# Channel-to-partition mapping, DRAM scratch layout, group-indicator construction and DMA counts of a two-stage GroupNorm + convolution kernel

A Trainium2 kernel in raw Bass, reviewed for correctness before it was run.

## The reference

~~~python
import numpy as np
import jax
import jax.numpy as jnp
def _softmax(x, axis=-1):
    return jax.nn.softmax(x, axis=axis)
def _gelu(x):
    return jax.nn.gelu(x, approximate=True)
def _silu(x):
    return jax.nn.silu(x)
def _sigmoid(x):
    return jax.nn.sigmoid(x)
def _layernorm(x, axis=-1, eps=1e-5):
    m = jnp.mean(x, axis=axis, keepdims=True)
    v = jnp.var(x, axis=axis, keepdims=True)
    return (x - m) / jnp.sqrt(v + eps)
def _scatter_add(tgt, idx, src, axis=0):
    return tgt.at[idx].add(src)
def _segment_sum(src, seg, n):
    return jax.ops.segment_sum(src, seg, n)
kernel_name = 'mk_conv_preact_d2_conv_nchw512_6dc32e'
def setup_inputs(seed: int = 0):
    np.random.seed(seed)
    _w = jnp.asarray
    def _rec_inputs():
        import jax
        import jax.numpy as jnp
        _gk = jax.random.key(seed)
        x = -9.26e-05 + 0.9999 * jax.random.normal(jax.random.fold_in(_gk, 1), (32, 512, 48, 48), jnp.float32)
        return x
    x = _rec_inputs()
    def _L0_conv_setup():
        import jax, jax.numpy as jnp
        import numpy as np
        K = 3
        M = 4
        key = jax.random.key(seed)
        ks = jax.random.split(key, 10)
        N, C, H, W = (32, 512, 48, 48)
        Cm = C // M
        P = 512
        sc = 0.05
        x = jax.random.normal(ks[0], (N, C, H, W), jnp.float32)
        Wc = jax.random.normal(ks[1], (Cm, C), jnp.float32) * sc
        bc = jax.random.normal(ks[2], (Cm,), jnp.float32) * sc
        Wkk = jax.random.normal(ks[3], (K * K,), jnp.float32) * sc
        bkk = jax.random.normal(ks[4], (K * K,), jnp.float32) * sc
        Wck = jax.random.normal(ks[5], (Cm, 2), jnp.float32) * sc
        bck = jax.random.normal(ks[6], (Cm,), jnp.float32) * sc
        b_ad = jax.random.normal(ks[7], (Cm,), jnp.float32) * sc
        Wf = jax.random.normal(ks[8], (P, Cm), jnp.float32) * sc
        bf = jax.random.normal(ks[9], (P,), jnp.float32) * sc
        return {'x': x, 'Wc': Wc, 'bc': bc, 'Wkk': Wkk, 'bkk': bkk, 'Wck': Wck, 'bck': bck, 'b_ad': b_ad, 'Wf': Wf, 'bf': bf}
    _L0_conv_all = _L0_conv_setup()
    _L0_conv_in = {k: v for k, v in _L0_conv_all.items() if k in ('Wc', 'bc', 'Wkk', 'bkk', 'Wck', 'bck', 'b_ad', 'Wf', 'bf', )}
    del _L0_conv_all
    def _L1_conv_setup():
        import jax, jax.numpy as jnp
        import numpy as np
        key = jax.random.key(seed)
        k1, k2 = jax.random.split(key)
        B, Cin, Cout, K, H, W = (32, 16, 16, 3, 256, 256)
        x = jax.random.normal(k1, (1, B * Cin, H, W), dtype=jnp.float32)
        kernels = jax.random.normal(k2, (B * Cout, Cin, K, K), dtype=jnp.float32)
        return {'x': x, 'kernels': kernels, 'batch_size': B}
    _L1_conv_all = _L1_conv_setup()
    _L1_conv_in = {k: v for k, v in _L1_conv_all.items() if k in ('kernels', )}
    del _L1_conv_all
    return {
        "x": x,
        "L0_conv_Wc": _L0_conv_in["Wc"],
        "L0_conv_bc": _L0_conv_in["bc"],
        "L0_conv_Wkk": _L0_conv_in["Wkk"],
        "L0_conv_bkk": _L0_conv_in["bkk"],
        "L0_conv_Wck": _L0_conv_in["Wck"],
        "L0_conv_bck": _L0_conv_in["bck"],
        "L0_conv_b_ad": _L0_conv_in["b_ad"],
        "L0_conv_Wf": _L0_conv_in["Wf"],
        "L0_conv_bf": _L0_conv_in["bf"],
        "L1_conv_kernels": _L1_conv_in["kernels"],
    }
def reference(x, L0_conv_Wc, L0_conv_bc, L0_conv_Wkk, L0_conv_bkk, L0_conv_Wck, L0_conv_bck, L0_conv_b_ad, L0_conv_Wf, L0_conv_bf, L1_conv_kernels):
    import jax
    import jax.numpy as jnp
    def _L0_conv_ref(x, Wc, bc, Wkk, bkk, Wck, bck, b_ad, Wf, bf):
        import jax, jax.numpy as jnp
        import numpy as np
        K = 3
        M = 4
        N, C, H, W = x.shape
        Cm = Wc.shape[0]
        k = K
        pad = (k - 1) // 2
        f = jax.nn.relu(jnp.einsum('oc,nchw->nohw', Wc, x) + bc[None, :, None, None])
        gk1 = jax.nn.relu(jnp.mean(x, axis=(2, 3)) @ Wc.T + bc)
        g_kern = (gk1[:, :, None] * Wkk[None, None, :] + bkk[None, None, :]).reshape(N, Cm, k, k)
        xm = x.reshape(N, C, k, H // k, k, W // k).max(axis=(3, 5))
        sk = jax.nn.relu(jnp.einsum('oc,nckl->nokl', Wc, xm) + bc[None, :, None, None])
        gs = jnp.stack([g_kern, sk], axis=2)
        dynW = jax.nn.relu(jnp.einsum('oj,ncjkl->nockl', Wck, gs) + bck[None, :, None, None, None])
        def conv_one(fn, wn):
            return jax.lax.conv_general_dilated(fn[None], wn, window_strides=(1, 1), padding=[(pad, pad), (pad, pad)])[0]
        y = jax.vmap(conv_one)(f, dynW) + b_ad[None, :, None, None]
        out = jnp.einsum('oc,nchw->nohw', Wf, y) + bf[None, :, None, None]
        return out
    def _L1_conv_ref(x, kernels, batch_size):
        import jax, jax.numpy as jnp
        import numpy as np
        return jax.lax.conv_general_dilated(x, kernels, window_strides=(1, 1), padding='SAME', dimension_numbers=('NCHW', 'OIHW', 'NCHW'), feature_group_count=batch_size)
    def _gn(v, G=32, eps=1e-5):
        B_, C_, H_, W_ = v.shape
        g = v.reshape(B_, G, C_ // G, H_, W_)
        m = jnp.mean(g, axis=(2, 3, 4), keepdims=True)
        s = jnp.var(g, axis=(2, 3, 4), keepdims=True)
        return ((g - m) / jnp.sqrt(s + eps)).reshape(v.shape)
    def _ln_c(v, eps=1e-6):
        m = jnp.mean(v, axis=1, keepdims=True)
        s = jnp.var(v, axis=1, keepdims=True)
        return (v - m) / jnp.sqrt(s + eps)
    def _ln_t(v, eps=1e-5):
        m = jnp.mean(v, axis=-1, keepdims=True)
        s = jnp.var(v, axis=-1, keepdims=True)
        return (v - m) / jnp.sqrt(s + eps)
    def _to_tokens(v):
        B_, C_, H_, W_ = v.shape
        return v.reshape(B_, C_, H_ * W_).transpose(0, 2, 1)
    def _from_tokens(t, like):
        B_, C_, H_, W_ = like.shape
        return t.transpose(0, 2, 1).reshape(B_, C_, H_, W_)
    x = x + _L0_conv_ref(_gn(x), L0_conv_Wc, L0_conv_bc, L0_conv_Wkk, L0_conv_bkk, L0_conv_Wck, L0_conv_bck, L0_conv_b_ad, L0_conv_Wf, L0_conv_bf)
    x = x + _L1_conv_ref(_gn(x), L1_conv_kernels, 32)
    return x
_drawn_inputs = setup_inputs
def setup_inputs(seed=0):
    import zlib
    import numpy as np
    out = dict(_drawn_inputs(seed))
    spreads = {}
    factors = {'L0_conv_bc': 8.0,
     'L0_conv_Wkk': 64.0,
     'L0_conv_bkk': 27.782,
     'L0_conv_b_ad': 44.279,
     'L0_conv_bf': 24.515}
    for name, (base, spread) in spreads.items():
        noise = np.random.default_rng([zlib.crc32(name.encode()), seed]).standard_normal(out[name].shape)
        drawn = base * np.exp(spread * noise) if base else spread * noise
        out[name] = jnp.asarray(drawn.astype(out[name].dtype))
    for name, factor in factors.items():
        out[name] = (out[name] * factor).astype(out[name].dtype)
    return out
~~~

## The kernel before

This version passed the check below.

Parts that the change does not touch are left out, as marked.

~~~python
from contextlib import ExitStack
import concourse.bass as bass
from concourse import mybir
F32 = mybir.dt.float32
F32R = mybir.dt.float32r
F16 = mybir.dt.float16
ALU = mybir.AluOpType
ACT = mybir.ActivationFunctionType
AX = mybir.AxisListType
P = 128
N, C, H, W = 32, 512, 48, 48
Q = C // P
PX = H * W
CM = 128
TAPS = 9
GC = 16
GQ = P // GC
G = C // GC
OR_ = 6
IR = OR_ + 2
NB = H // OR_
M6 = OR_ * GC
BW = NB * W
SLOTS = H + 2
TILES = [(0, 10), (10, 10), (20, 10), (30, 10), (40, 8)]
NT = len(TILES)
X_TILES = ((0, 3), (3, NT))
MAXW = 480
UNITS = NT * Q
EPS = 1e-5
XSCALE = 256.0
WSCALE = 8192.0
XS_RING, HL_RING, U_RING = 5, 4, 2
C_BANKS = 3
C_AFTER = (2, 4, 6, 8)
D_FIRST = 13
EARLY = 3
LATE = {D_FIRST + 1: (0, 1), D_FIRST + 2: (2, 3)}
AT_X1_SUMS = D_FIRST + 2
AT_X1_MEANS = D_FIRST + 3
AT_SQUARES = (18, 20, 23, 26)
AT_X1_VARIANCES = 27
AT_SPREAD = AT_X1_VARIANCES + 1
AT_MEANS = D_FIRST + 4
AT_SUMS = (D_FIRST + 5, D_FIRST + 7)
AT_VARIANCES = D_FIRST + 6
AT_ROOT = D_FIRST + 9
AT_SCALED = D_FIRST + 9
AT_X_LOW = (28, 29, 30, 31)
AT_SCALES = 6
SQ_BLOCKS = ((0, 3), (3, 5), (5, 8))
SQUARES = Q * len(SQ_BLOCKS)
PREP_AT = (5, 6, 7, 8, 9, 11)
PREP_IN_B = (4, 2)
PREP_C = (0, 2, 3, 4, 3)
PREP_FIRST = (0, 0, 1, 2, 3)
DYN_LOW_AT = 10
CELL = 16
BANDS = H // CELL
BAND = CELL * W
PIECES = Q * BANDS
assert 2 * PIECES == len(PREP_AT) + sum(PREP_IN_B) + sum(PREP_C) == Q * sum(PREP_FIRST)
STAGES = 4
HALF = BAND // 2
def row_parts(r0, rows):
    out, r = [], r0
    while r < r0 + rows:
        e = min(r0 + rows, (r // OR_ + 1) * OR_)
        out.append((r, e - r))
        r = e
    return out
PARTS = [row_parts(r0, rows) for r0, rows in TILES]
PART_SUM = [sum(len(p) for p in PARTS[:t]) for t in range(NT + 1)]
X1_OPS = Q * PART_SUM[NT]
def x1_count(t, c):
    return Q * PART_SUM[t] + (c + 1) * len(PARTS[t])
def partition_of(p):
    return GC * {0: 6, 7: 7}.get(p, p - 1)
CONSTS = 13
K_PARTS = 3
T_SLOT = [0, 1, 0, 2]
def build(nc, x, wct, bc, wkk, bkk, wck, bck, b_ad, wft, bf, kt, out):
    x_d = x.rearrange("n (q p) h w -> n p q (h w)", q=Q)
    scratch = nc.dram_tensor("x1_rows", (N, C, SLOTS, W), F32, kind="Internal").ap()
    sc_w = scratch.rearrange("n (q p) s w -> n p q (s w)", q=Q)
    sc_r = scratch.rearrange("n (q j c) s w -> n q c j (s w)", q=Q, c=GC)
    with ExitStack() as ctx:
        def sb(name, shape, dt=F32):
            return ctx.enter_context(nc.sbuf_tensor(name, shape, dt))
        def bank(name):
            return ctx.enter_context(nc.psum_tensor(name, [P, 512], F32))
        def sem(name):
            return ctx.enter_context(nc.semaphore(name))
        xb = sb("xb", [P, Q, PX])
        x1b = sb("x1b", [P, Q, OR_, NB, W])
        mrow = sb("mrow", [P, Q, W])
        tb = sb("tb", [P, 3, GQ, NB, W])
        fh = sb("fh", [P, H + 2, W + 2], F32R)
        fl = sb("fl", [P, H + 2, W + 2], F32R)
        k_h = sb("k_h", [P, G, 3, M6], F16)
        k_l = sb("k_l", [P, G, 3, M6], F16)
        xs = sb("xs", [P, XS_RING, 2, MAXW], F32R)
        hl = sb("hl", [P, HL_RING, 2, NB, W + 2], F16)
        un = sb("un", [P, U_RING, NB, W])
        dynh = sb("dynh", [P, TAPS, CM], F32R)
        dynl = sb("dynl", [P, TAPS, CM], F32R)
        dtmp = sb("dtmp", [P, TAPS, CM])
        wc = sb("wc", [P, Q, CM])
        wch = sb("wch", [P, Q, CM], F32R)
        wcl = sb("wcl", [P, Q, CM], F32R)
        wfh = sb("wfh", [P, C], F32R)
        wfl = sb("wfl", [P, C], F32R)
        rows = sb("rows", [P, 3, CM])
        ind = sb("ind", [P, GQ, GC])
        ones = sb("ones", [P, P])
        bmat = sb("bmat", [P, CM], F32R)
        onesr = sb("onesr", [P, W], F32R)
        ind8 = sb("ind8", [P, GQ])
        bcc = sb("bcc", [P, 1])
        badc = sb("badc", [P, 1])
        bfc = sb("bfc", [P, Q])
        kk9 = sb("kk9", [P, 2, TAPS])
        eps = sb("eps", [P, 2])
# ... lines 124 to 136 left out
        vb = sb("vb", [P, 5, Q])
        spread = sb("spread", [P, 2, Q, GQ])
        vt = sb("vt", [P, 5, G])
        s_t = sb("s_t", [P, G])
# ... lines 141 to 145 left out
        const_in = sem("const_in")
        kt_in = sem("kt_in")
        x_first = [sem(f"x_first{c}") for c in range(Q)]
        x_in = [sem(f"x_in{i}") for i in range(2)]
        t_in = [sem(f"t_in{c}") for c in range(Q)]
        staged = [sem(f"staged{i}") for i in range(STAGES)]
        x1_out = sem("x1_out")
        stored = [sem(f"stored{c}") for c in range(Q)]
        pool_const = sem("pool_const")
        bands_zero = sem("bands_zero")
        k_scaled = sem("k_scaled")
        k_hi = sem("k_hi")
        k_lo = sem("k_lo")
        kmax_all = sem("kmax_all")
        kmax_part = sem("kmax_part")
        vec_const = sem("vec_const")
        dve_const = sem("dve_const")
        dve_prep = sem("dve_prep")
        dve_dyn = sem("dve_dyn")
# ... lines 165 to 198 left out
        out_done = sem("out_done")
        def f32(ap):
            return ap.bitcast(F32)
        wcs = dtmp[:, 0:Q, :]
# ... lines 203 to 208 left out
        def kernel_part(i):
            m = GQ * BW
            b = (2, 0, 1)[i]
            return stage_flat[:, b * m:(b + 1) * m], kh_flat[:, b * m:(b + 1) * m], kl_flat[:, b * m:(b + 1) * m]
        x_stage = stage_flat[:, 2 * GQ * BW:].rearrange("p (s m) -> p s m", s=STAGES)
        def t_slot(c):
            return tb[:, T_SLOT[c], :, :, :]
        def reached(eng, semaphore, value):
            if not isinstance(value, int) or value > 0:
                eng.wait_ge(semaphore, value)
# ... lines 219 to 222 left out
                step(n)
            step(N - 1, more=False)
        block = ctx.enter_context(nc.Block())
        @block.sync
        def _(sp):
            def load_x(n, part):
                t0, t1 = X_TILES[part]
                sp.wait_ge(x1_done, (n - 1) * X1_OPS + Q * PART_SUM[t1])
                lo, hi = TILES[t0][0] * W, (TILES[t1 - 1][0] + TILES[t1 - 1][1]) * W
                sp.dma_start(xb[:, :, lo:hi], x_d[n, :, :, lo:hi]).then_inc(x_in[part], 16)
            def stage_x(n, pieces):
                for i in pieces:
                    c, band = divmod(i, BANDS)
                    sp.wait_ge(prep_done, PIECES * n + i - STAGES + 1 if i >= STAGES else PIECES * n)
                    sp.dma_start(x_stage[:, i % STAGES, :], x_d[n, :, c, band * BAND:(band + 1) * BAND]).then_inc(staged[i % STAGES], 16)
            def write_x1(n):
                sp.wait_ge(x1_done, (n + 1) * X1_OPS)
                sp.wait_ge(mrow_done, n + 1)
                dst = sc_w[n]
                src = x1b[:, :, :, :, :].rearrange("p q k b w -> p q (k b w)")
                sp.dma_start(dst[:, :, 0:BW], src[:, :, 0:BW]).then_inc(x1_out, 16)
                sp.dma_start(dst[:, :, BW:BW + W], mrow[:, :, :]).then_inc(x1_out, 16)
                sp.dma_start(dst[:, :, BW + W:5 * BW + W], src[:, :, BW:5 * BW]).then_inc(x1_out, 16)
                sp.dma_start(dst[:, :, 5 * BW + W:5 * BW + 2 * W], mrow[:, :, :]).then_inc(x1_out, 16)
                sp.dma_start(dst[:, :, 5 * BW + 2 * W:], src[:, :, 5 * BW:]).then_inc(x1_out, 16)
            def load_t(n, c):
                if c == 0:
                    sp.wait_ge(x1_out, (n + 1) * 80)
                reached(sp, stored[{0: 2, 2: 0}.get(c, c)], (n + 1 if c == 2 else n) * 16)
                for p in range(IR):
                    at = {0: 5 * BW + W, 1: 0, 6: 5 * BW + 2 * W, 7: W}.get(p, (p - 1) * BW + W)
                    k = partition_of(p)
                    sp.dma_start(t_slot(c)[k:k + GC].rearrange("c j b w -> c j (b w)"),
                                 sc_r[n, c, :, :, at:at + BW]).then_inc(t_in[c], 16)
            def store(n, c):
                sp.wait_ge(out_done, n * G + (c + 1) * GQ)
                sp.dma_start(out[n, c], t_slot(c)[0:M6].rearrange("p j b w -> p (j b w)")).then_inc(stored[c], 16)
            def step(n, d=True, more=True):
                if more:
                    reached(sp, stored[3], (n - 1) * 16 if d else 0)
                    if not d:
                        sp.wait_ge(k_lo, 1)
                    stage_x(n + 1, range(STAGES + 2))
                if d:
                    store(n - 1, 0)
                    load_t(n - 1, 2)
                if more:
                    stage_x(n + 1, range(STAGES + 2, PIECES))
                    load_x(n + 1, 0)
                    sp.wait_ge(prep_done, PIECES * (n + 2))
                if d:
                    load_t(n - 1, 3)
# ... lines 275 to 278 left out
                    store(n - 1, 1)
                    store(n - 1, 2)
                if not d:
                    sp.wait_ge(k_lo, K_PARTS)
                load_t(n, 0)
                load_t(n, 1)
                if d:
                    store(n - 1, 3)
            for c in range(Q):
                sp.dma_start(xb[:, c, :], x_d[0, :, c, :]).then_inc(x_first[c], 16)
            for dst, src in ((wc[:, :, :], wct), (dtmp[:, 0:4, :].rearrange("p a b -> p (a b)"), wft),
                             (rows[:, 0, :], wck[0].partition_broadcast(P)), (rows[:, 1, :], wck[1].partition_broadcast(P)),
                             (rows[:, 2, :], bck.partition_broadcast(P)), (kk9[:, 0, :], wkk.partition_broadcast(P)),
                             (kk9[:, 1, :], bkk.partition_broadcast(P)), (bcc[:, :], bc.rearrange("(p a) -> p a", a=1)),
                             (badc[:, :], b_ad.rearrange("(p a) -> p a", a=1)), (bfc[:, :], bf),
                             (dtmp[0:1, Q, :], bc.rearrange("(a p) -> a p", a=1)),
                             (dtmp[32:33, Q, :], bc.rearrange("(a p) -> a p", a=1)), (kt_once, kt_flat)):
                sp.dma_start(dst, src).then_inc(const_in, 16)
            sp.wait_ge(bands_zero, 1)
            for p in range(IR):
                lo, hi = max(0, p - 2), min(OR_ - 1, p)
                k, at = partition_of(p), 2 - p + lo
                sp.dma_start(stage[k:k + GC, :, lo * GC:(hi + 1) * GC],
                             kt[:, :, at * GC:(at + hi - lo + 1) * GC]).then_inc(kt_in, 16)
            images(sp, step)
            load_t(N - 1, 3)
            store(N - 1, 0)
            load_t(N - 1, 2)
            store(N - 1, 1)
            store(N - 1, 2)
            store(N - 1, 3)
            for c in range(Q):
                sp.wait_ge(stored[c], N * 16)
        @block.gpsimd
        def _(pool):
            pool.memset(stage, 0.0).then_inc(bands_zero, 1)
            pool.memset(ind[:, :, :], 1.0 / GC).then_inc(pool_const, 1)
            pool.memset(ind8[:, :], 1.0).then_inc(pool_const, 1)
            pool.wait_ge(pool_const, 2)
            for n, (base, mult, step_) in enumerate(((0, 1, -GC), (GC - 1, -1, GC))):
                pool.affine_select(out=ind[:, :, :], in_=ind[:, :, :], compare_op=ALU.is_ge, fill=0.0, base=base,
                                   pattern=[[step_, GQ], [0, GC]], channel_multiplier=mult).then_inc(pool_const, 1)
                pool.affine_select(out=ind8[:, :], in_=ind8[:, :], compare_op=ALU.is_ge, fill=0.0, base=base,
                                   pattern=[[step_, GQ]], channel_multiplier=mult).then_inc(pool_const, 1)
                pool.wait_ge(pool_const, 4 + 2 * n)
            pool.wait_ge(kmax_part, 1)
            pool.partition_all_reduce(kout[:, 1:2], kout[:, 0:1], P, bass.bass_isa.ReduceOp.max).then_inc(kmax_all, 1)
            for i in range(K_PARTS):
                pool.wait_ge(k_hi, i + 1)
                scaled, high, low = kernel_part(i)
                pool.tensor_tensor(low, scaled, high, ALU.subtract).then_inc(k_lo, 1)
            def d_groups(n, groups):
                for g in groups:
                    pool.wait_ge(hl_hi, n * G + g + 1)
                    pool.tensor_tensor(hl[:, g % HL_RING, 1, :, 1:W + 1], un[:, g % U_RING], hl[:, g % HL_RING, 0, :, 1:W + 1],
                                       ALU.subtract).then_inc(hl_lo, 1)
            def step(n, d=True, more=True):
                if d:
                    d_groups(n - 1, range(G))
            images(pool, step)
            d_groups(N - 1, range(G))
        @block.scalar
        def _(act):
            def d_groups(n, groups):
                for g in groups:
                    if g % GQ == 0:
                        act.wait_ge(t_in[g // GQ], (n + 1) * 16 * IR)
                    if g == 0:
                        act.wait_ge(st_done, n + 1)
                    reached(act, hl_lo, n * G + g - U_RING + 1)
                    act.activation(un[:, g % U_RING], t_slot(g // GQ)[:, g % GQ], ACT.Identity,
                                   bias=b_t[:, g:g + 1], scale=s_t[:, g:g + 1]).then_inc(u_done, 1)
                    act.wait_ge(u_done, n * G + g + 1)
                    reached(act, d_mm, n * G + g - HL_RING + 1)
                    act.activation(hl[:, g % HL_RING, 0, :, 1:W + 1], un[:, g % U_RING], ACT.Copy).then_inc(hl_hi, 1)
            def f_high(n, t):
                r0, nr = TILES[t]
                act.wait_ge(a_mm, n * UNITS + Q * (t + 1))
                if t == 0:
                    reached(act, b_mm, n * NT)
                act.activation(fh[:, r0 + 1:r0 + 1 + nr, 1:W + 1], pac[t % 2][:, 0:nr * W].rearrange("p (r w) -> p r w", w=W),
                               ACT.Relu).then_inc(f_hi, 1)
            def a_phase(n, d):
                for t, (r0, nr) in enumerate(TILES):
                    for c in range(Q):
                        i = t * Q + c
                        if i == 0:
                            act.wait_ge(negm_done, n + 1)
                            reached(act, sq_done, n * SQUARES)
                        if not d and t == 0:
                            act.wait_ge(x_first[c], 16)
                        for part, (t0, _) in enumerate(X_TILES):
                            if d and c == 0 and t == t0:
                                act.wait_ge(x_in[part], n * 16)
                        reached(act, a_mm, n * UNITS + i - XS_RING + 1)
                        act.activation(xs[:, i % XS_RING, 0, 0:nr * W], xb[:, c, r0 * W:(r0 + nr) * W], ACT.Identity,
                                       bias=negm[:, c:c + 1]).then_inc(xs_hi, 1)
                    if t:
                        f_high(n, t - 1)
                    if d and t == 1:
                        root_second(n - 1)
                if d:
                    d_groups(n - 1, range(EARLY))
                f_high(n, NT - 1)
            def y_high(n, t):
                nr = TILES[t][1]
                act.wait_ge(b_mm, n * NT + t + 1)
                reached(act, c_mm, n * UNITS + Q * (t - 1) if t >= 2 else n * UNITS)
                act.activation(xs[:, t % 2, 0, 0:nr * W], pb[t % 2][:, 0:nr * W], ACT.Identity,
                               bias=badc[:, 0:1]).then_inc(y_hi, 1)
            def center(n):
                act.wait_ge(x1_done, n * X1_OPS + Q * PART_SUM[1])
                reached(act, var_done, n)
                act.activation(cen[:, :], sums[:, :, 0], ACT.Copy, scale=-1.0 / (OR_ * W)).then_inc(cen_done, 1)
            def square(n, i):
                part, c = divmod(i, Q)
# ... lines 395 to 401 left out
                act.activation(xs[:, 2:XS_RING].rearrange("p a b m -> p (a b m)")[:, 0:OR_ * m].rearrange("p (k m) -> p k m", k=OR_),
                               x1b[:, c, :, lo:hi, :].rearrange("p k b w -> p k (b w)"), ACT.Square, bias=cen[:, c:c + 1],
                               accum_out=m2[:, c, part:part + 1]).then_inc(sq_done, 1)
            def root_first(n):
                act.wait_ge(stat_mm, 3 * n + 2)
# ... lines 407 to 411 left out
            def kernels(i):
                if i == 0:
                    act.wait_ge(kt_in, IR * 16)
                    act.wait_ge(vec_const, 2)
                scaled, high, _ = kernel_part(i)
# ... lines 417 to 453 left out
        def _(vec):
# ... lines 455 to 463 left out
            def memsets():
                vec.memset(f32(fh[:, :, :]), 0.0)
                vec.memset(f32(fl[:, :, :]), 0.0)
                vec.memset(hl[:, :, :, :, :], 0.0)
                vec.memset(f32(onesr[:, :]), 1.0)
                vec.memset(ones[:, :], 1.0 / GC)
                vec.memset(f32(bmat[:, :]), 0.0)
                vec.memset(eps[:, 0:1], EPS)
                vec.memset(eps[:, 1:2], EPS / XSCALE ** 2).then_inc(vec_const, 1)
            def kernel_maximum():
                vec.wait_ge(const_in, CONSTS * 16)
                vec.tensor_reduce(kout[:, 0:1], kt_once, AX.X, ALU.max, apply_absolute_value=True).then_inc(kmax_part, 1)
            def constants():
                vec.wait_ge(vec_const, 1)
                wf32 = dtmp[:, 0:4, :].rearrange("p a b -> p (a b)")
                vec.tensor_copy(bmat[0:1, :], dtmp[0:1, Q, :])
                vec.tensor_copy(bmat[32:33, :], dtmp[32:33, Q, :])
                go_const(vec.tensor_copy(wfh[:, :], wf32))
                vec.tensor_tensor(wfl[:, :], wf32, f32(wfh[:, :]), ALU.subtract)
                go_const(vec.tensor_tensor(dtmp[32:33, Q + 1, :], dtmp[32:33, Q, :], f32(bmat[32:33, :]), ALU.subtract))
                go_const(vec.tensor_copy(bmat[32:33, :], dtmp[32:33, Q + 1, :]))
                vec.wait_ge(kmax_all, 1)
                go_const(vec.tensor_scalar(kout[:, 3:4], kout[:, 1:2], 1e-30, 1.0 / WSCALE, ALU.max, ALU.mult))
                go_const(vec.reciprocal(kout[:, 0:1], kout[:, 3:4]))
                vec.tensor_scalar(kout[:, 2:3], kout[:, 3:4], 1.0 / XSCALE, None, ALU.mult).then_inc(vec_const, 1)
            def inverse_root(out_, sd, half_v, go):
                go(vec.reciprocal(out_, sd))
                go(vec.tensor_tensor(sd, out_, out_, ALU.mult))
                go(vec.tensor_tensor(sd, sd, half_v, ALU.mult))
                return vec.scalar_tensor_tensor(out=out_, in0=sd, scalar=1.5, in1=out_, op0=ALU.add, op1=ALU.mult)
            def prep_half(n, h, first=False):
                i, part = divmod(h, 2)
                c, band = divmod(i, BANDS)
                if first:
                    vec.wait_ge(x_first[c], 16)
                    src = xb[:, c, band * BAND:(band + 1) * BAND]
                else:
                    vec.wait_ge(staged[i % STAGES], ((n - 1) * BANDS + i // STAGES + 1) * 16)
                    src = x_stage[:, i % STAGES, :]
                for half in range(2) if part == 0 else ():
                    vec.bn_stats(bst[:, c, 2 * band + half, :], src[:, half * HALF:(half + 1) * HALF])
                if part == 1:
                    vec.tensor_reduce(mx[:, c, 3 * band:3 * band + 3], src.rearrange("p (r l w) -> p l r w", r=CELL, l=3),
                                      AX.XY, ALU.max).then_inc(prep_done, 1)
            PREP_LINKS = 8
            def prep_means(n):
# ... lines 510 to 514 left out
            def prep_variances(n):
                vec.wait_ge(stat_mm, 3 * n + 1)
                vec.tensor_scalar(negm[:, :], ps[:, 0:Q], -1.0, None, ALU.mult).then_inc(negm_done, 1)
                vec.wait_ge(negm_done, n + 1)
                vec.tensor_tensor(va[:, 0, :], mv[:, :, 0], negm[:, :], ALU.add).then_inc(dve_prep, 1)
                vec.wait_ge(dve_prep, PREP_LINKS * n + 1)
                vec.tensor_tensor(va[:, 1, :], va[:, 0, :], va[:, 0, :], ALU.mult).then_inc(dve_prep, 1)
                vec.wait_ge(dve_prep, PREP_LINKS * n + 2)
                vec.tensor_tensor(va[:, 2, :], va[:, 1, :], mv[:, :, 1], ALU.add).then_inc(stat_ready, 1)
                for c in range(Q):
                    vec.tensor_scalar(cent[:, c, 0:TAPS], cent[:, c, 0:TAPS], negm[:, c:c + 1], None, ALU.add)
                vec.tensor_copy(cent[:, :, TAPS], va[:, 0, :]).then_inc(cent_done, 1)
            def prep_scaled(n, step):
                if step == 0:
                    at = [2]
                    def go(ins):
                        at[0] += 1
                        ins.then_inc(dve_prep, 1)
                        vec.wait_ge(dve_prep, PREP_LINKS * n + at[0])
                    vec.wait_ge(sd_done, n + 1)
                    go(vec.tensor_scalar(va[:, 4, :], ps[:, 8:8 + Q], EPS, -0.5, ALU.add, ALU.mult))
# ... lines 536 to 547 left out
            DYN_LINKS = 4
            DYN_HALVES = (range(5, TAPS), range(5))
            def dyn_inputs(n, taps):
                vec.wait_ge(stat_mm, 3 * n + 3)
                vec.tensor_scalar(ggs[:, :], ps[:, 16:16 + TAPS + 1], bcc[:, 0:1], 0.0, ALU.add, ALU.max).then_inc(dve_dyn, 1)
                vec.wait_ge(dve_dyn, DYN_LINKS * n + 1)
                vec.scalar_tensor_tensor(out=gk[:, :], in0=kk9[:, 0, :], scalar=ggs[:, TAPS:TAPS + 1], in1=kk9[:, 1, :],
                                         op0=ALU.mult, op1=ALU.add).then_inc(dve_dyn, 1)
            def dyn_maxima(n, taps):
                for k in taps:
# ... lines 558 to 560 left out
            def dyn_global(n, taps):
                vec.wait_ge(dve_dyn, DYN_LINKS * (n + 1))
                for k in taps:
                    ins = vec.scalar_tensor_tensor(out=dtmp[:, k, :], in0=rows[:, 0, :], scalar=gk[:, k:k + 1], in1=dtmp[:, k, :],
                                                   op0=ALU.mult, op1=ALU.add)
                ins.then_inc(dyn_sum, 1)
            def dyn_low(n):
                vec.wait_ge(dyn_hi, n + 1)
                vec.scalar_tensor_tensor(out=dynl[:, :, :], in0=dtmp[:, :, :], scalar=0.0, in1=f32(dynh[:, :, :]),
                                         op0=ALU.max, op1=ALU.subtract).then_inc(dyn_done, 1)
            STAT_LINKS = 12
            def x1_means(n):
                vec.wait_ge(x1_done, (n + 1) * X1_OPS)
                vec.tensor_reduce(vb[:, 0, :], sums[:, :, :], AX.X, ALU.add).then_inc(dve_stat, 1)
                vec.wait_ge(dve_stat, STAT_LINKS * n + 1)
                vec.tensor_scalar(nmean[:, :], vb[:, 0, :], -1.0 / PX, None, ALU.mult).then_inc(nmean_done, 1)
            def x1_group_means(n):
                vec.wait_ge(stat_mm2, 2 * n + 1)
                reached(vec, x1_out, n * 80)
                vec.tensor_scalar(mrow[:, :, :], ps[:, 32:32 + Q].unsqueeze(2).to_broadcast([P, Q, W]), -1.0, None,
                                  ALU.mult).then_inc(mrow_done, 1)
                vec.tensor_tensor(vb[:, 1, :], ps[:, 32:32 + Q], nmean[:, :], ALU.subtract).then_inc(dve_stat, 1)
                vec.wait_ge(dve_stat, STAT_LINKS * n + 2)
                vec.tensor_tensor(vb[:, 2, :], vb[:, 1, :], vb[:, 1, :], ALU.mult).then_inc(dve_stat, 1)
                vec.tensor_tensor(vb[:, 3, :], cen[:, :], nmean[:, :], ALU.subtract).then_inc(dve_stat, 1)
                vec.wait_ge(dve_stat, STAT_LINKS * n + 4)
                vec.tensor_tensor(vb[:, 3, :], vb[:, 3, :], vb[:, 3, :], ALU.mult).then_inc(dve_stat, 1)
                vec.wait_ge(dve_stat, STAT_LINKS * n + 5)
                vec.tensor_tensor(vb[:, 2, :], vb[:, 2, :], vb[:, 3, :], ALU.subtract).then_inc(dve_stat, 1)
            def x1_variances(n):
                vec.wait_ge(sq_done, (n + 1) * SQUARES)
                vec.tensor_reduce(vb[:, 4, :], m2[:, :, :], AX.X, ALU.add).then_inc(dve_stat, 1)
                vec.wait_ge(dve_stat, STAT_LINKS * n + 7)
                vec.scalar_tensor_tensor(out=vb[:, 0, :], in0=vb[:, 4, :], scalar=1.0 / PX, in1=vb[:, 2, :],
                                         op0=ALU.mult, op1=ALU.add).then_inc(var_done, 1)
                vec.wait_ge(var_done, n + 1)
                mask = ind8[:, :].unsqueeze(1).to_broadcast([P, Q, GQ])
                vec.tensor_tensor(spread[:, 0], nmean[:, :].unsqueeze(2).to_broadcast([P, Q, GQ]), mask, ALU.mult)
                vec.tensor_tensor(spread[:, 1], vb[:, 0, :].unsqueeze(2).to_broadcast([P, Q, GQ]), mask,
                                  ALU.mult).then_inc(stat_ready2, 1)
            SCALE_STEPS = 6
            def x1_scales(n, step):
                if step:
                    vec.wait_ge(dve_stat, STAT_LINKS * n + 7 + step)
                if step == 0:
                    vec.wait_ge(sd2_done, n + 1)
                    vec.tensor_scalar(vt[:, 1, :], ps[:, 96:96 + G], -0.5 * XSCALE ** -2, -0.5 * EPS * XSCALE ** -2, ALU.mult,
                                      ALU.add).then_inc(dve_stat, 1)
                elif step == 1:
                    reached(vec, u_done, n * G)
                    vec.reciprocal(s_t[:, :], vt[:, 0, :]).then_inc(dve_stat, 1)
                elif step == 2:
                    vec.tensor_tensor(vt[:, 0, :], s_t[:, :], s_t[:, :], ALU.mult).then_inc(dve_stat, 1)
                elif step == 3:
                    vec.tensor_tensor(vt[:, 0, :], vt[:, 0, :], vt[:, 1, :], ALU.mult).then_inc(dve_stat, 1)
                elif step == 4:
                    vec.scalar_tensor_tensor(out=s_t[:, :], in0=vt[:, 0, :], scalar=1.5, in1=s_t[:, :], op0=ALU.add,
                                             op1=ALU.mult).then_inc(dve_stat, 1)
                else:
                    vec.tensor_tensor(b_t[:, :], ps[:, 64:64 + G], s_t[:, :], ALU.mult).then_inc(st_done, 1)
            def x_low(n, i):
                t, c = divmod(i, Q)
                r0, nr = TILES[t]
                vec.wait_ge(xs_hi, n * UNITS + i + 1)
                vec.scalar_tensor_tensor(out=xs[:, i % XS_RING, 1, 0:nr * W], in0=xb[:, c, r0 * W:(r0 + nr) * W],
                                         scalar=negm[:, c:c + 1], in1=f32(xs[:, i % XS_RING, 0, 0:nr * W]),
                                         op0=ALU.add, op1=ALU.subtract).then_inc(xs_lo, 1)
            def f_low(n, t):
                r0, nr = TILES[t]
# ... lines 630 to 633 left out
                                         op1=ALU.subtract).then_inc(f_lo, 1)
            def y_low(n, t):
                nr = TILES[t][1]
                vec.wait_ge(y_hi, n * NT + t + 1)
                vec.scalar_tensor_tensor(out=xs[:, t % 2, 1, 0:nr * W], in0=pb[t % 2][:, 0:nr * W], scalar=badc[:, 0:1],
                                         in1=f32(xs[:, t % 2, 0, 0:nr * W]), op0=ALU.add,
                                         op1=ALU.subtract).then_inc(y_lo, 1)
            def residual(n, t, c):
                if t == 0 and c == 0:
                    reached(vec, x1_out, n * 80)
                vec.wait_ge(c_mm, n * UNITS + t * Q + c + 1)
                acc = pac[(t * Q + c) % C_BANKS]
                r0 = TILES[t][0]
                for j, (r, m) in enumerate(PARTS[t]):
                    k, b = r % OR_, r // OR_
                    vec.scalar_tensor_tensor(
                        out=x1b[:, c, k:k + m, b, :], in0=acc[:, (r - r0) * W:(r - r0 + m) * W].rearrange("p (r w) -> p r w", w=W),
                        scalar=bfc[:, c:c + 1], in1=xb[:, c, r * W:(r + m) * W].rearrange("p (r w) -> p r w", w=W),
                        op0=ALU.add, op1=ALU.add,
                        accum_out=sums[:, c, PART_SUM[t] + j:PART_SUM[t] + j + 1]).then_inc(x1_done, 1)
            def output(n, g):
                if isinstance(n, int) and n == 0 and g == 0:
                    vec.wait_ge(vec_const, 2)
                vec.wait_ge(d_mm, n * G + g + 1)
                dst = t_slot(g // GQ)[0:M6, g % GQ]
                vec.scalar_tensor_tensor(out=dst, in0=pd[g % 2][0:M6, 0:BW].rearrange("p (b w) -> p b w", w=W),
                                         scalar=kout[0:M6, 2:3], in1=dst, op0=ALU.mult, op1=ALU.add).then_inc(out_done, 1)
            def step(n, d=True, more=True):
                for t in range(NT):
# ... lines 663 to 715 left out
                        if g == AT_MEANS:
                            prep_means(n + 1)
                        if g == AT_VARIANCES:
                            prep_variances(n + 1)
                        if AT_SCALED <= g < AT_SCALED + 3:
                            prep_scaled(n + 1, g - AT_SCALED)
                        if g in AT_X_LOW:
                            x_low(n + 1, AT_X_LOW.index(g))
            memsets()
            vec.wait_ge(pool_const, 6)
            for h in range(2 * PIECES):
                prep_half(0, h, first=True)
            prep_means(0)
            kernel_maximum()
            prep_variances(0)
            constants()
            for i in range(3):
                prep_scaled(0, i)
            images(vec, step)
# ... lines 735 to 739 left out
        def _(pe):
# ... lines 741 to 788 left out
            def group_mean(n):
                pe.wait_ge(stat_ready, 3 * n + 1)
                pe.matmul(ps[:, 0:Q], ind_m, mv[:, :, 0], start=True, stop=True).then_inc(stat_mm, 1)
            def group_variance(n):
                pe.wait_ge(stat_ready, 3 * n + 2)
                pe.matmul(ps[:, 8:8 + Q], ind_m, va[:, 2, :], start=True, stop=True).then_inc(stat_mm, 1)
            def kernel_inputs(n):
                pe.wait_ge(stat_ready, 3 * n + 3)
# ... lines 797 to 800 left out
            def x1_group_means(n):
                pe.wait_ge(nmean_done, n + 1)
                pe.matmul(ps[:, 32:32 + Q], ind_m, nmean[:, :], start=True, stop=True).then_inc(stat_mm2, 1)
            def x1_spread(n):
                pe.wait_ge(stat_ready2, n + 1)
                pe.matmul(ps[:, 64:64 + 2 * G], ones[:, :], spread[:, :, :, :].rearrange("p a q j -> p (a q j)"),
                          start=True, stop=True).then_inc(stat_mm2, 1)
            def step(n, d=True, more=True):
# ... lines 809 to 819 left out
                for g in range(D_FIRST, G):
                    for c in LATE.get(g, ()):
                        c_unit(n, NT - 1, c)
                    if d:
                        d_group(n - 1, g)
                    if g == AT_X1_MEANS:
                        x1_group_means(n)
                    if g == AT_SUMS[0] and more:
                        group_mean(n + 1)
                    if g == AT_SUMS[1] and more:
                        group_variance(n + 1)
                    if g == AT_SPREAD:
                        if not d:
                            pe.wait_ge(k_lo, K_PARTS)
                        x1_spread(n)
            ind_m = ind[:, :, :].rearrange("p j c -> p (j c)")
            pe.wait_ge(pool_const, 6)
            group_mean(0)
            group_variance(0)
            pe.wait_ge(vec_const, 2)
            images(pe, step)
            for g in range(G):
                d_group(N - 1, g)
INPUTS = ["x", "wct", "bc", "wkk", "bkk", "wck", "bck", "b_ad", "wft", "bf", "kt"]
def kernel(x, L0_conv_Wc, L0_conv_bc, L0_conv_Wkk, L0_conv_bkk, L0_conv_Wck, L0_conv_bck, L0_conv_b_ad, L0_conv_Wf,
           L0_conv_bf, L1_conv_kernels):
    import numpy as np
    from concourse import bacc
    from concourse.bass_utils import run_bass_kernel_spmd
    laid_out = {
        "x": np.asarray(x),
        "wct": np.asarray(L0_conv_Wc).reshape(CM, Q, P).transpose(2, 1, 0),
        "bc": np.asarray(L0_conv_bc),
        "wkk": np.asarray(L0_conv_Wkk),
        "bkk": np.asarray(L0_conv_bkk),
        "wck": np.asarray(L0_conv_Wck).T,
        "bck": np.asarray(L0_conv_bck),
        "b_ad": np.asarray(L0_conv_b_ad),
        "wft": np.asarray(L0_conv_Wf).T,
        "bf": np.asarray(L0_conv_bf).reshape(Q, P).T,
        "kt": np.asarray(L1_conv_kernels).reshape(G, GC, GC, 3, 3).transpose(2, 0, 4, 3, 1)[:, :, :, ::-1, :].reshape(GC, G * 3, 3 * GC),
    }
    nc = bacc.Bacc("TRN2", target_bir_lowering=False, num_devices=1, dynamic_dma_scratch_size=1024)
    arrays, aps = {}, {}
    for name in INPUTS:
        a = np.ascontiguousarray(laid_out[name])
        arrays[name] = a
        aps[name] = nc.dram_tensor(name, a.shape, mybir.dt.from_np(a.dtype), kind="ExternalInput").ap()
    out = nc.dram_tensor("out", (N, Q, M6, GQ * BW), F32, kind="ExternalOutput").ap()
    build(nc, *[aps[name] for name in INPUTS], out)
    r = run_bass_kernel_spmd(nc, [arrays], core_ids=[0])
    got = r.results[0]["out"].reshape(N, Q, OR_, GC, GQ, NB, W)
    return np.ascontiguousarray(got.transpose(0, 1, 4, 3, 5, 2, 6)).reshape(N, C, H, W)
~~~

## The change

The change renumbers the SBUF partitions so that a channel `q*128 + j*16 + c` sits on partition `c*8 + j`. The scratch tensor between the two convolutions is laid out as `(n, q, k, p, m)`. With that order the pair (row phase, channel in group) merges into one DRAM stride, so the six interior row blocks of a `tb` tile arrive in one 96-partition DMA and the two halos in one each: three transfers instead of eight. Weights, biases and the group matrix are permuted to match, and the semaphore totals follow the new DMA counts.

~~~diff
--- before.py
+++ after.py
@@ -20,9 +20,9 @@
 IR = OR_ + 2
 NB = H // OR_
 M6 = OR_ * GC
 BW = NB * W
-SLOTS = H + 2
+ROW = BW + 2 * W
 TILES = [(0, 10), (10, 10), (20, 10), (30, 10), (40, 8)]
 NT = len(TILES)
 X_TILES = ((0, 3), (3, NT))
 MAXW = 480
@@ -77,14 +77,17 @@
 def partition_of(p):
     return GC * {0: 6, 7: 7}.get(p, p - 1)
 CONSTS = 13
 K_PARTS = 3
+X1_DMAS = 16 * (Q + 2)
+T_DMAS = 3
 T_SLOT = [0, 1, 0, 2]
 def build(nc, x, wct, bc, wkk, bkk, wck, bck, b_ad, wft, bf, kt, out):
-    x_d = x.rearrange("n (q p) h w -> n p q (h w)", q=Q)
-    scratch = nc.dram_tensor("x1_rows", (N, C, SLOTS, W), F32, kind="Internal").ap()
-    sc_w = scratch.rearrange("n (q p) s w -> n p q (s w)", q=Q)
-    sc_r = scratch.rearrange("n (q j c) s w -> n q c j (s w)", q=Q, c=GC)
+    x_d = x.rearrange("n (q j c) h w -> n q c j (h w)", q=Q, c=GC)
+    scratch = nc.dram_tensor("x1_rows", (N, Q, OR_, P, ROW), F32, kind="Internal").ap()
+    sc_w = scratch.rearrange("n q k p m -> n q p k m")
+    sc_m = scratch.rearrange("n q k p m -> n k p q m")
+    sc_k = scratch.rearrange("n q k (c j) m -> n q (k c) j m", j=GQ)
     with ExitStack() as ctx:
         def sb(name, shape, dt=F32):
             return ctx.enter_context(nc.sbuf_tensor(name, shape, dt))
         def bank(name):
@@ -110,9 +113,9 @@
         wcl = sb("wcl", [P, Q, CM], F32R)
         wfh = sb("wfh", [P, C], F32R)
         wfl = sb("wfl", [P, C], F32R)
         rows = sb("rows", [P, 3, CM])
-        ind = sb("ind", [P, GQ, GC])
+        ind = sb("ind", [P, GC, GQ])
         ones = sb("ones", [P, P])
         bmat = sb("bmat", [P, CM], F32R)
         onesr = sb("onesr", [P, W], F32R)
         ind8 = sb("ind8", [P, GQ])
@@ -151,8 +154,9 @@
         staged = [sem(f"staged{i}") for i in range(STAGES)]
         x1_out = sem("x1_out")
         stored = [sem(f"stored{c}") for c in range(Q)]
         pool_const = sem("pool_const")
+        group_const = sem("group_const")
         bands_zero = sem("bands_zero")
         k_scaled = sem("k_scaled")
         k_hi = sem("k_hi")
         k_lo = sem("k_lo")
@@ -228,33 +232,32 @@
             def load_x(n, part):
                 t0, t1 = X_TILES[part]
                 sp.wait_ge(x1_done, (n - 1) * X1_OPS + Q * PART_SUM[t1])
                 lo, hi = TILES[t0][0] * W, (TILES[t1 - 1][0] + TILES[t1 - 1][1]) * W
-                sp.dma_start(xb[:, :, lo:hi], x_d[n, :, :, lo:hi]).then_inc(x_in[part], 16)
+                for c in range(Q):
+                    sp.dma_start(xb[:, c, lo:hi], x_d[n, c, :, :, lo:hi]).then_inc(x_in[part], 16)
             def stage_x(n, pieces):
                 for i in pieces:
                     c, band = divmod(i, BANDS)
                     sp.wait_ge(prep_done, PIECES * n + i - STAGES + 1 if i >= STAGES else PIECES * n)
-                    sp.dma_start(x_stage[:, i % STAGES, :], x_d[n, :, c, band * BAND:(band + 1) * BAND]).then_inc(staged[i % STAGES], 16)
+                    sp.dma_start(x_stage[:, i % STAGES, :], x_d[n, c, :, :, band * BAND:(band + 1) * BAND]).then_inc(staged[i % STAGES], 16)
             def write_x1(n):
                 sp.wait_ge(x1_done, (n + 1) * X1_OPS)
                 sp.wait_ge(mrow_done, n + 1)
-                dst = sc_w[n]
-                src = x1b[:, :, :, :, :].rearrange("p q k b w -> p q (k b w)")
-                sp.dma_start(dst[:, :, 0:BW], src[:, :, 0:BW]).then_inc(x1_out, 16)
-                sp.dma_start(dst[:, :, BW:BW + W], mrow[:, :, :]).then_inc(x1_out, 16)
-                sp.dma_start(dst[:, :, BW + W:5 * BW + W], src[:, :, BW:5 * BW]).then_inc(x1_out, 16)
-                sp.dma_start(dst[:, :, 5 * BW + W:5 * BW + 2 * W], mrow[:, :, :]).then_inc(x1_out, 16)
-                sp.dma_start(dst[:, :, 5 * BW + 2 * W:], src[:, :, 5 * BW:]).then_inc(x1_out, 16)
+                src = x1b[:, :, :, :, :].rearrange("p q k b w -> p q k (b w)")
+                sp.dma_start(sc_m[n, 0, :, :, W + BW:], mrow[:, :, :]).then_inc(x1_out, 16)
+                sp.dma_start(sc_m[n, OR_ - 1, :, :, 0:W], mrow[:, :, :]).then_inc(x1_out, 16)
+                for c in range(Q):
+                    sp.dma_start(sc_w[n, c, :, :, W:W + BW], src[:, c]).then_inc(x1_out, 16)
             def load_t(n, c):
                 if c == 0:
-                    sp.wait_ge(x1_out, (n + 1) * 80)
+                    sp.wait_ge(x1_out, (n + 1) * X1_DMAS)
                 reached(sp, stored[{0: 2, 2: 0}.get(c, c)], (n + 1 if c == 2 else n) * 16)
-                for p in range(IR):
-                    at = {0: 5 * BW + W, 1: 0, 6: 5 * BW + 2 * W, 7: W}.get(p, (p - 1) * BW + W)
-                    k = partition_of(p)
-                    sp.dma_start(t_slot(c)[k:k + GC].rearrange("c j b w -> c j (b w)"),
-                                 sc_r[n, c, :, :, at:at + BW]).then_inc(t_in[c], 16)
+                above, below = partition_of(0), partition_of(IR - 1)
+                dst = t_slot(c).rearrange("p j b w -> p j (b w)")
+                sp.dma_start(dst[0:M6], sc_k[n, c, :, :, W:W + BW]).then_inc(t_in[c], 16)
+                sp.dma_start(dst[above:above + GC], sc_k[n, c, M6 - GC:M6, :, 0:BW]).then_inc(t_in[c], 16)
+                sp.dma_start(dst[below:below + GC], sc_k[n, c, 0:GC, :, 2 * W:]).then_inc(t_in[c], 16)
             def store(n, c):
                 sp.wait_ge(out_done, n * G + (c + 1) * GQ)
                 sp.dma_start(out[n, c], t_slot(c)[0:M6].rearrange("p j b w -> p (j b w)")).then_inc(stored[c], 16)
             def step(n, d=True, more=True):
@@ -284,9 +287,9 @@
                 load_t(n, 1)
                 if d:
                     store(n - 1, 3)
             for c in range(Q):
-                sp.dma_start(xb[:, c, :], x_d[0, :, c, :]).then_inc(x_first[c], 16)
+                sp.dma_start(xb[:, c, :], x_d[0, c]).then_inc(x_first[c], 16)
             for dst, src in ((wc[:, :, :], wct), (dtmp[:, 0:4, :].rearrange("p a b -> p (a b)"), wft),
                              (rows[:, 0, :], wck[0].partition_broadcast(P)), (rows[:, 1, :], wck[1].partition_broadcast(P)),
                              (rows[:, 2, :], bck.partition_broadcast(P)), (kk9[:, 0, :], wkk.partition_broadcast(P)),
                              (kk9[:, 1, :], bkk.partition_broadcast(P)), (bcc[:, :], bc.rearrange("(p a) -> p a", a=1)),
@@ -311,17 +314,13 @@
                 sp.wait_ge(stored[c], N * 16)
         @block.gpsimd
         def _(pool):
             pool.memset(stage, 0.0).then_inc(bands_zero, 1)
-            pool.memset(ind[:, :, :], 1.0 / GC).then_inc(pool_const, 1)
-            pool.memset(ind8[:, :], 1.0).then_inc(pool_const, 1)
-            pool.wait_ge(pool_const, 2)
-            for n, (base, mult, step_) in enumerate(((0, 1, -GC), (GC - 1, -1, GC))):
-                pool.affine_select(out=ind[:, :, :], in_=ind[:, :, :], compare_op=ALU.is_ge, fill=0.0, base=base,
-                                   pattern=[[step_, GQ], [0, GC]], channel_multiplier=mult).then_inc(pool_const, 1)
-                pool.affine_select(out=ind8[:, :], in_=ind8[:, :], compare_op=ALU.is_ge, fill=0.0, base=base,
-                                   pattern=[[step_, GQ]], channel_multiplier=mult).then_inc(pool_const, 1)
-                pool.wait_ge(pool_const, 4 + 2 * n)
+            pool.memset(ind[:, :, :], 1.0).then_inc(pool_const, 1)
+            for n, sign in enumerate((1, -1)):
+                pool.wait_ge(pool_const, n + 1)
+                pool.affine_select(out=ind[:, :, :], in_=ind[:, :, :], compare_op=ALU.is_ge, fill=0.0, base=0,
+                                   pattern=[[-sign * GQ, GC], [-sign, GQ]], channel_multiplier=sign).then_inc(pool_const, 1)
             pool.wait_ge(kmax_part, 1)
             pool.partition_all_reduce(kout[:, 1:2], kout[:, 0:1], P, bass.bass_isa.ReduceOp.max).then_inc(kmax_all, 1)
             for i in range(K_PARTS):
                 pool.wait_ge(k_hi, i + 1)
@@ -341,9 +340,9 @@
         def _(act):
             def d_groups(n, groups):
                 for g in groups:
                     if g % GQ == 0:
-                        act.wait_ge(t_in[g // GQ], (n + 1) * 16 * IR)
+                        act.wait_ge(t_in[g // GQ], (n + 1) * 16 * T_DMAS)
                     if g == 0:
                         act.wait_ge(st_done, n + 1)
                     reached(act, hl_lo, n * G + g - U_RING + 1)
                     act.activation(un[:, g % U_RING], t_slot(g // GQ)[:, g % GQ], ACT.Identity,
@@ -368,9 +367,9 @@
                         if not d and t == 0:
                             act.wait_ge(x_first[c], 16)
                         for part, (t0, _) in enumerate(X_TILES):
                             if d and c == 0 and t == t0:
-                                act.wait_ge(x_in[part], n * 16)
+                                act.wait_ge(x_in[part], n * 16 * Q)
                         reached(act, a_mm, n * UNITS + i - XS_RING + 1)
                         act.activation(xs[:, i % XS_RING, 0, 0:nr * W], xb[:, c, r0 * W:(r0 + nr) * W], ACT.Identity,
                                        bias=negm[:, c:c + 1]).then_inc(xs_hi, 1)
                     if t:
@@ -469,8 +468,14 @@
                 vec.memset(ones[:, :], 1.0 / GC)
                 vec.memset(f32(bmat[:, :]), 0.0)
                 vec.memset(eps[:, 0:1], EPS)
                 vec.memset(eps[:, 1:2], EPS / XSCALE ** 2).then_inc(vec_const, 1)
+            def groups():
+                vec.wait_ge(pool_const, 3)
+                vec.tensor_reduce(ind8[:, :], ind[:, :, :].rearrange("p c j -> p j c"), AX.X, ALU.add).then_inc(group_const, 1)
+                vec.wait_ge(group_const, 1)
+                vec.tensor_scalar(ind[:, :, :], ind8[:, :].unsqueeze(1).to_broadcast([P, GC, GQ]), 1.0 / GC, None,
+                                  ALU.mult).then_inc(group_const, 1)
             def kernel_maximum():
                 vec.wait_ge(const_in, CONSTS * 16)
                 vec.tensor_reduce(kout[:, 0:1], kt_once, AX.X, ALU.max, apply_absolute_value=True).then_inc(kmax_part, 1)
             def constants():
@@ -575,9 +580,9 @@
                 vec.wait_ge(dve_stat, STAT_LINKS * n + 1)
                 vec.tensor_scalar(nmean[:, :], vb[:, 0, :], -1.0 / PX, None, ALU.mult).then_inc(nmean_done, 1)
             def x1_group_means(n):
                 vec.wait_ge(stat_mm2, 2 * n + 1)
-                reached(vec, x1_out, n * 80)
+                reached(vec, x1_out, n * X1_DMAS)
                 vec.tensor_scalar(mrow[:, :, :], ps[:, 32:32 + Q].unsqueeze(2).to_broadcast([P, Q, W]), -1.0, None,
                                   ALU.mult).then_inc(mrow_done, 1)
                 vec.tensor_tensor(vb[:, 1, :], ps[:, 32:32 + Q], nmean[:, :], ALU.subtract).then_inc(dve_stat, 1)
                 vec.wait_ge(dve_stat, STAT_LINKS * n + 2)
@@ -639,9 +644,9 @@
                                          in1=f32(xs[:, t % 2, 0, 0:nr * W]), op0=ALU.add,
                                          op1=ALU.subtract).then_inc(y_lo, 1)
             def residual(n, t, c):
                 if t == 0 and c == 0:
-                    reached(vec, x1_out, n * 80)
+                    reached(vec, x1_out, n * X1_DMAS)
                 vec.wait_ge(c_mm, n * UNITS + t * Q + c + 1)
                 acc = pac[(t * Q + c) % C_BANKS]
                 r0 = TILES[t][0]
                 for j, (r, m) in enumerate(PARTS[t]):
@@ -721,9 +726,9 @@
                             prep_scaled(n + 1, g - AT_SCALED)
                         if g in AT_X_LOW:
                             x_low(n + 1, AT_X_LOW.index(g))
             memsets()
-            vec.wait_ge(pool_const, 6)
+            groups()
             for h in range(2 * PIECES):
                 prep_half(0, h, first=True)
             prep_means(0)
             kernel_maximum()
@@ -831,10 +836,10 @@
                     if g == AT_SPREAD:
                         if not d:
                             pe.wait_ge(k_lo, K_PARTS)
                         x1_spread(n)
-            ind_m = ind[:, :, :].rearrange("p j c -> p (j c)")
-            pe.wait_ge(pool_const, 6)
+            ind_m = ind[:, :, :].rearrange("p c j -> p (c j)")
+            pe.wait_ge(group_const, 2)
             group_mean(0)
             group_variance(0)
             pe.wait_ge(vec_const, 2)
             images(pe, step)
@@ -847,17 +852,17 @@
     from concourse import bacc
     from concourse.bass_utils import run_bass_kernel_spmd
     laid_out = {
         "x": np.asarray(x),
-        "wct": np.asarray(L0_conv_Wc).reshape(CM, Q, P).transpose(2, 1, 0),
+        "wct": np.asarray(L0_conv_Wc).reshape(CM, Q, GQ, GC).transpose(3, 2, 1, 0).reshape(P, Q, CM),
         "bc": np.asarray(L0_conv_bc),
         "wkk": np.asarray(L0_conv_Wkk),
         "bkk": np.asarray(L0_conv_bkk),
         "wck": np.asarray(L0_conv_Wck).T,
         "bck": np.asarray(L0_conv_bck),
         "b_ad": np.asarray(L0_conv_b_ad),
-        "wft": np.asarray(L0_conv_Wf).T,
-        "bf": np.asarray(L0_conv_bf).reshape(Q, P).T,
+        "wft": np.asarray(L0_conv_Wf).T.reshape(CM, Q, GQ, GC).transpose(0, 1, 3, 2).reshape(CM, C),
+        "bf": np.asarray(L0_conv_bf).reshape(Q, GQ, GC).transpose(2, 1, 0).reshape(P, Q),
         "kt": np.asarray(L1_conv_kernels).reshape(G, GC, GC, 3, 3).transpose(2, 0, 4, 3, 1)[:, :, :, ::-1, :].reshape(GC, G * 3, 3 * GC),
     }
     nc = bacc.Bacc("TRN2", target_bir_lowering=False, num_devices=1, dynamic_dma_scratch_size=1024)
     arrays, aps = {}, {}
~~~

## The check

The check is the build for the chip, then a run in the instruction-level simulator with its race detector on. The run must end, and the outputs must be finite and agree with the reference within bounds. The ways it can end:

A. it passes
B. a data race: two accesses to the same memory (SBUF, PSUM or DRAM) that nothing orders, a PSUM bank conflict among them
C. a semaphore race: a wait that different increments can meet, or an increment or clear that is not ordered with a wait and can change what the wait sees
D. deadlock or hang: instructions wait on each other for ever, whether the build finds the cycle, the simulator stops, or the run times out
E. NaN or inf turns up in an output or on the way
F. wrong values: finite, but they differ from the reference by more than the check allows
G. a read of memory that was never written or still holds another tile's data, or an access out of bounds
H. the build refuses the kernel: no space, an operand or instruction that the hardware rules do not allow, or a check of the builder such as low-precision accumulation
I. the chip stops the program with an error

## The review, before the run

**x loads (least trusted).** `x_d` is now `"n (q j c) h w -> n q c j (h w)"`. In `sp.dma_start(xb[:, c, lo:hi], x_d[n, c, :, :, lo:hi])` the destination is `[128, L]` and the source `[16, 8, L]`. On the DRAM side c and j cannot merge, because their strides are 2304 and 16·2304.
- Element counts agree, and row-major order gives partition `c*8 + j`, as intended.
- The SBUF side keeps partitions in dim 0, so it does not write the non-leading partition step that the Trainium skill's DMA page warns against.
- The slowest dims, 128 and 16, share 16 engines.
- The remaining risk is a builder check on equal shapes. Every visible DMA here that does not read `x_d` matches dim for dim. Splitting the load per `c` holds each side to three dims.

**Scratch addressing.** `ROW = 384 + 96 = 480`.
- In `sc_k`, c has stride 8·480 and count 16, which equals k's stride 128·480, so `(k c)` merges into 96 entries.
- Interior: dst partition `k*16 + c` reads `W:W+BW`, all of it written by the four `sc_w` DMAs.
- Upper halo, partition 96: entries 80..95 are k=5, columns `0:BW`. That is the pad, then rows 5..41, so block b gets row 6b−1.
- Lower halo, partition 112: k=0, columns `2*W:`. That is rows 6..42, then the pad, so block b gets row 6b+6.
- The pads are written by `sc_m[n, OR_ - 1, :, :, 0:W]` and `sc_m[n, 0, :, :, W + BW:]`. The pad columns never written (for example k=0, `0:W`) are never read.
- The six writes of an image are disjoint, and different images use different addresses.

**Semaphore counts.**
- `x1_out`: 2 + 4 DMAs give 96 per image, equal to `X1_DMAS`. The waits in `load_t`, `residual` and `x1_group_means` all use it, so reuse of `x1b` and `mrow` stays ordered.
- `t_in`: 3·16 per image, against `(n + 1) * 16 * T_DMAS`.
- `x_in[part]`: 4·16 per image, against `n * 16 * Q`. Waiting for the full total is sound although four DMAs share the semaphore.
- `x_first[c]` and `staged` still get one DMA per count.

**Buffer reuse.** `load_x` keeps its `x1_done` wait, `stage_x` its `prep_done` wait and `load_t` its `stored` wait. The vector engine reads `xb` in `x_low` only after `xs_hi`, which follows the scalar engine's `x_in` wait.

**Group indicator.**
- Pool: memset (1), select `p − 8c − j ≥ 0` (2), select the negation (3), with a wait before each select. The result is the identity.
- `groups()` waits for `pool_const` 3 and reduces over c, so `ind8[p, j] = [p % 8 == j]`.
- It waits for `group_const` 1 before overwriting `ind` with `ind8/16`, which orders the write after the read of `ind` and after the write of `ind8`.
- PE waits for `group_const` 2 before `group_mean(0)`.
- Later reads of `ind8` in `x1_variances` are on the vector engine, which has already waited for its write.
- There is no cycle: the pool engine finishes `ind` before it waits for `kmax_part`.

**Weights.**
- `wct` is transposed to (c, j, q, cm), so its rows are `c*8 + j`.
- `wft` columns become `q*128 + c*8 + j`, which puts the output of the 1×1 conv on the new partitions.
- `bf` follows the same order. Mid-channel constants are untouched.
- `spread`/`ones` sums over all partitions and gives group `q*8 + j` as before.
- `kt` and `out` depend only on the `tb` layout, which is unchanged.

**Numerics, space, PSUM.** Only the order of partition sums moves. `ind` keeps its size, one semaphore is added, and no PSUM bank changes owner.

Chances: A 77%, B 4%, C 1%, D 2%, E 1%, F 4%, G 1%, H 9%, I 1%.

Forecast: A.

## The result

The version passed the check. It also gave the right result on a Trainium2 chip.

## Why

The version passed the check and gave the right result on a chip. The explanations below come from reading the code. Every slip named is hypothetical and was not run.

**Paired shapes in the x loads.** `sp.dma_start(xb[:, c, lo:hi], x_d[n, c, :, :, lo:hi])` pairs a `[128, L]` destination with a `[16, 8, L]` source. The build accepted it. The right output shows that the elements are paired in row-major order, so source `(c, j)` lands on partition `c*8 + j`. Writing the view as `j c` instead of `c j` would have put each channel on its old partition while the weights expect the new one, which gives wrong finite values.

**Scratch addresses.** In `sc_k`, c has stride 8·480 and count 16, which is exactly k's stride of 128·480. `(k c)` is therefore one dimension of 96.
- The interior transfer reads `W:W+BW`.
- The upper halo reads rows 80 to 95, which are k=5, at `0:BW`: the pad, then blocks 0 to 6.
- The lower halo reads rows 0 to 15, which are k=0, at `2*W:`, columns 96 to 479: blocks 1 to 7, then the pad.

`write_x1` writes the left pad only at k=5 and the right pad only at k=0, and those are the only pads read. Exchanging the phase indices `0` and `OR_ - 1` in the two `mrow` destinations would have made both halo loads read DRAM that was never written.

**Completion counts.** Each image has six scratch writes, so `x1_out` rises by 96, which is `X1_DMAS`. A wait left at 80 per image could have passed with 16 of the first image's 96 increments outstanding, and with more outstanding for later images. `x_in[part]` rises by 64 per image from image 1 on and is awaited at `n * 16 * Q`. A wait left at `n * 16` could have passed after a quarter of the total.

`t_in[c]` rises by 48 per image and is awaited at `(n + 1) * 16 * T_DMAS`. Had the wait kept `IR`, it would have asked for 128. In code order on SP, `load_t(0, 0)` stands near the end of the first step. `store(0, 0)` then comes in the next step, before `load_t(1, 0)`. The scalar engine would wait for increments that lie behind that store. The store would wait for `out_done`, which needs the scalar engine's `hl_hi`. That is a hang.

Several transfers share one semaphore, but every wait asks for the full total. The next image's transfers are issued only behind `x1_done` or `stored`, so they cannot fill a shortfall.

**Group matrix.** The two selects, with a wait before each, leave ones where `p = 8c + j`. `groups()` reduces that over c to `ind8`, which is 1 where `p % 8 == j`. It then waits on `vec.wait_ge(group_const, 1)` before overwriting `ind`, the tile the reduction reads. PE starts behind `pe.wait_ge(group_const, 2)`. Had PE waited for `pool_const` 3 instead, that wait would not have covered the overwrite, and any order with the matmul would have rested on `group_mean`'s wait for `stat_ready`. The values 1 and 1/16 are exact in fp32.

**Permuted constants.** `wct`, `wft` and `bf` all use the order `(c, j)` within a quarter. This matches `xb`, `x1b` and the residual's `bfc[:, c:c+1]`. Leaving one of the three in the old order would have given wrong finite values. `spread` sums over all partitions, so group `q*8 + j` keeps its place, and the layouts of `tb`, `kt` and `out` are untouched.

**Not settled.** No run with a part left out is shown, so the result confirms the whole and not each link. It also says nothing of whether three transfers per tile are faster than eight.

## On a chip

A simulator pass leaves open the real finishing order of the several transfers that share `x_in`, `t_in` and `x1_out`; the Trainium skill's page "DMA: Bandwidth & Descriptors" says that only the full count means all data has landed, and the code waits for full totals. Here the result also reports the right output on a Trainium2 chip, which closes the question for that run but does not measure the margins.

## The review in hindsight

The forecast was right. Three steps decided it.

- The address arithmetic under "Scratch addressing": showing that c's stride times 16 equals k's stride, and then naming the row each halo block receives, settled both the merged dimension and the pads.
- The totals: 96, 48 and 64 increments per image were each compared with the wait that uses them, including the two less obvious users of `x1_out` in `residual` and `x1_group_means`.
- The group matrix was evaluated to `[p % 8 == j]`, and the overwrite of `ind` was matched with its wait.

The place given least trust, "a builder check on equal shapes", was a reasonable doubt. No visible line of the earlier version pairs a `[128, L]` side with a `[16, 8, L]` side, so nothing shown could close it before the build. The review gave H 9% and still chose A, on equal element counts and row-major order, which the result bears out. No real flaw stands out.

## What to carry to other kernels

When a change renumbers partitions, list every tensor with a channel axis (data, weights on both sides, biases, group masks, scratch) and check that each uses the same order. When it changes how many DMAs feed a semaphore, recount the increments per trip and find every wait on that semaphore, including waits that guard reuse of a source buffer. Merge two dimensions of a DRAM view only after checking that the inner one's stride times its count equals the outer one's stride, and match every padded column that is read with the transfer that writes it.
